# A change to a kernel

A Trainium2 kernel in raw Bass. Each change is traced through the code before it is run; then its result is given, and at the end why.

## The inputs

From the reference program:

~~~python
kernel_name = 'mk_gnn_preln_d2_gnn_r8_1e8d78'
~~~

The reference program's inputs, by name, type and shape:

~~~text
x: float32 [3750, 256]
src: int32 [120000]
dst: int32 [120000]
edge_type_8: int32 [120000]
L0_gnn_conv_weights: float32 [8, 4, 256, 64]
L0_gnn_attn_l: float32 [8, 4, 64]
L0_gnn_attn_r: float32 [8, 4, 64]
L0_gnn_h_bias: float32 [256]
L1_gnn_basis: float32 [4, 256, 256]
L1_gnn_comp: float32 [8, 4]
L1_gnn_loop_w: float32 [256, 256]
L1_gnn_h_bias: float32 [256]
L1_gnn_ln_gamma: float32 [256]
L1_gnn_ln_beta: float32 [256]
~~~

## The kernel

This version passes the check below. Parts that the changes do not touch are left out, as marked.

~~~python
from contextlib import ExitStack
import concourse.bass as bass
import numpy as np
from concourse import mybir
N, E, D, NREL, NH, HD = 3750, 120000, 256, 8, 4, 64
NB = 30
TAIL = N - (NB - 1) * 128
PAIRS = (E + NB * 255) // 256
CH = 2 * PAIRS
G = 32
KT = -(-CH // 128)
PAD = KT * 128 - CH
GROUPS = [(PAD, G - PAD)] + [(k, G) for k in range(G, KT * 128, G)]
SLOTS = E // 128 + NB
TWOS = (SLOTS - NB) // 2 * 2
# ... lines 16 to 23 stand in the diff
ROW0 = D + NH
WIDE = NREL * (ROW0 + NH)
CW = 424
FAR = 1048576.0
NEG = -1e30
CUT = 1e31
BIG = float(2.0**100)
F32, I32, BF16, FR = mybir.dt.float32, mybir.dt.int32, mybir.dt.bfloat16, mybir.dt.float32r
U8 = mybir.dt.uint8
UPPER = -4096
ND = 5
CUTS = 15
SIGNS = 21
TURN = 22
ALU = mybir.AluOpType
ACT = mybir.ActivationFunctionType
AX = mybir.AxisListType.X
VE, SE, SYE = mybir.EngineType.DVE, mybir.EngineType.Activation, mybir.EngineType.SP
def program(nc, x, src, dst, et, w0, al, ar, hb0, basis, comp, loopw, hb1, gam, bet, out):
    tab0 = nc.dram_tensor("tab0", [NB * 128 * NREL, ROW0], F32).ap()
    tab1 = nc.dram_tensor("tab1", [NB * 128 * NREL, D], F32).ap()
    bytes0, bytes1 = (t.rearrange("(o r) f -> o (r f)", o=1).bitcast(U8) for t in (tab0, tab1))
    w1d = [nc.dram_tensor(f"w1d{i}", [128, 2, 2304], F32).ap() for i in range(2)]
    sdst = nc.dram_tensor("sdst", [EP, 1], F32).ap()
    skey = nc.dram_tensor("skey", [EP, 1], F32).ap()
    okey = nc.dram_tensor("okey", [E], F32).ap()
    place = nc.dram_tensor("place", [N, 1], F32).ap()
    dlt = nc.dram_tensor("dlt", [KT * 128, 128], BF16).ap()
    typ = nc.dram_tensor("typ", [KT * 128, 128], BF16).ap()
    qd = nc.dram_tensor("qd", [KT * 128, 127], F32).ap()
    maskd = nc.dram_tensor("maskd", [6, KT, 4, 4, G], F32).ap()
    rtot = nc.dram_tensor("rtot", [ER], F32).ap()
    ctx = ExitStack()
    with ctx:
        def sb(name, shape, dt=F32):
            return ctx.enter_context(nc.sbuf_tensor(name, shape, dt))
        def sem(name):
            return ctx.enter_context(nc.semaphore(name))
        def over(name, shape, dt, at):
            return nc.alloc_sbuf_tensor_at(name, shape, dt, offset=at)[tuple(slice(None) for _ in shape)]
        X = sb("X", [128, NB, D])
        acc_at = nc.sbuf_base
        ACC = sb("ACC", [128, NB * ROW0])
        zx_at = nc.sbuf_base
        ZX = sb("ZX", [128, (2 * G + 2) * ROW0 + 4])[:, 4:(2 * G + 2) * ROW0 + 4]
        z_at = zx_at + 4 * ROW0 + 16
        Z = ZX[:, ROW0:(2 * G + 1) * ROW0]
        FE = Z.rearrange("p (s k f) -> p s k f", s=2, f=ROW0)
        STF = Z[:, 0:2 * NREL * ROW0].rearrange("p (s n) -> p s n", s=2)
        ST = [Z[:, a:a + 2 * NREL * ROW0].rearrange("p (s r f) -> p s r f", s=2, f=ROW0) for a in (0, G * ROW0)]
        z0 = 2 * NREL * ROW0
        W0 = Z[:, z0:z0 + 4096].rearrange("p (c n) -> p c n", c=2)
        BAS = Z[:, z0 + 4096:z0 + 6144].rearrange("p (c b o) -> p c b o", c=2, b=4)
        PRD = Z[:, z0 + 6144:z0 + 8192]
        oh_at = nc.sbuf_base
        OHZ = sb("OHZ", [128, 2 * G * 128])
        OH = OHZ.rearrange("p (s k d) -> p s k d", s=2, d=128)
        ERB = ACC[:, 6656:6656 + NB * 32]
        DLB = OHZ[:, G * 128:].bitcast(BF16).rearrange("p (s k e) -> p s k e", s=2, e=128)
        ALR = (OHZ[:, 4800:6848], Z[:, z0 + 4096:z0 + 6144])
        DN, SN, TN, KN, JN = (OHZ[0:ER, EC * i:EC * (i + 1)] for i in range(5))
        TK = OHZ[:, 4800:5824].rearrange("p (t e) -> p t e", e=128)
        TL = OHZ[:, 5824:6848].rearrange("p (t e) -> p t e", e=128)
        H = OHZ[:, 6848:7360].rearrange("p (s f) -> p s f", s=2)
        H1 = OHZ[:, 6144:6912].rearrange("p (s f) -> p s f", s=3)
        MR = OHZ[0:48, 7360:7872].rearrange("p (g h k) -> p g h k", g=4, h=4)
# ... lines 90 to 100 left out
        before, ident, after = IDX[:, 0:128], IDX[:, 1:129], IDX[:, 2:130]
# ... lines 102 to 304 left out
        s_nmean, s_sq, s_sg, s_first = (sem(f"s_{n}") for n in ("nmean", "sq", "sg", "first"))
# ... lines 306 to 323 left out
        d_fe = [[sem(f"d_fe{i}{j}") for j in range(4)] for i in range(2)]
        d_wj = [sem(f"d_wj{j}") for j in range(4)]
        d_out = sem("d_out")
        d_q = [sem(f"d_q{i}") for i in range(6)]
        d_r = [sem(f"d_r{i}") for i in range(4)]
        s_rk, d_rows = sem("s_rk"), sem("d_rows")
        NG = len(GROUPS)
        full = (NB - 1) * 128
        XS = ((0, 2), (2, 6), (6, 14), (14, 22), (22, NB - 1))
        NORMS = [(0, 2), (2, 6)] + [(a, a + 3) for a in range(6, NB, 3)]
        NPAIR = CH // 2
        NUNIT = len(UNITS)
        FIN = 11
        def x_of(k):
            return next((i for i, (a, b) in enumerate(XS) if k < b), len(XS))
        def norm_of(b):
            return next(i for i, (a, c) in enumerate(NORMS) if b < c) + 1
        def hx_of(layer, b, i):
            return HXA[:, i, b, :] if layer == 0 and b < ND else HX[layer][:, i, b % 2, :]
        def product_no(layer, b, j):
            if layer == 0 and b < ND:
                return 4 * b + j + 1 if j < 4 else 4 * ND + b + 1
            return 5 * b + j + 1 if layer == 0 else 5 * NB + 4 * b + j + 1
        def last_product(layer, b):
            return product_no(layer, b, 4 if layer == 0 else 3)
        def h_of(layer, b):
            return H[:, b % 2, :] if layer == 0 else H1[:, b % 3, :]
        def reuses_hx(layer, b):
            return b > 1 and (layer == 1 or b >= ND + 2)
        def pair_no(g, q):
            return (GROUPS[g][0] - PAD) // 2 + q
        def units_before(k):
            return sum(a < k for a, n in UNITS)
        def units_of(g):
            k0, n = GROUPS1[g]
            return range(units_before(k0), units_before(k0 + n))
        def quarters(g):
            return -(-GROUPS[g][1] // 8)
        def batch_no(g, c):
            return sum(quarters(i) for i in range(g)) + c // 8
        def halves(g):
            return 2 if GROUPS[g][1] > 4 else 1
        def scored(g, half):
            return sum(halves(i) for i in range(g)) + half + 1
        def all_scored(g):
            return scored(g, halves(g) - 1)
        def mask_loads(g):
            return 1 if GROUPS[g][1] == G else 4
        def added_in_turn(g):
            return 0 if GROUPS[g][1] <= 8 else 9 if g == NG - 1 else 4
        def cuts(g):
            return (6, 10, 14) if g == NG - 1 else (5, 8, 11)
        def fetched(g):
            return GROUPS[g][1] - (direct0(g) is not None)
        def landed(layer, g, k):
            if layer == 0:
                return d_fe[g % 2][0], sum(16 * fetched(i) for i in range(g % 2, g + 1, 2))
            before = sum(16 * fetched(i) for i in range(g % 2, NG, 2)) if k == 0 else 0
            return d_fe[g % 2][k], before + sum(16 * (part(i, c) == k) for i in range(g % 2, g + 1, 2) for c in range(GROUPS1[i][1])
                                               if not direct(GROUPS1[i][0] + c))
        def part(g, c):
            return c // 4 if g == len(GROUPS1) - 1 else c // 8
        def direct(k):
            return k in BY_SP or k in BY_ACT
        def place_of(k):
            by = BY_SP if k in BY_SP else BY_ACT
# ... lines 390 to 396 stand in the diff
            a, n = ROW0 * (base0(g) + 1), GROUPS[g][1]
            return ZX[:, a:a + n * ROW0].rearrange("p (k f) -> p k f", f=ROW0)
        def direct_sem(g):
            return d_r[g % 4]
        def direct_uses(g):
            return sum(direct0(i) is not None for i in range(g % 4, g + 1, 4))
        def row_loads0(e, engine, g, first, last):
            k = direct0(g)
            c = GROUPS[g][0] + k
            if g >= 4 and first == 0:
                e.wait_ge(s_pair, pair_no(g - 4, k // 2) + 1)
            for p in range(first, last, 16):
                at = nc.values_load_multi_w_load_instructions(
                    ROWKEY0[c % 128:c % 128 + 1, c // 128 * 128 + p:c // 128 * 128 + p + 16], engines=[engine],
                    min_val=0, max_val=4 * ROW0 * (NB * 128 * NREL - 1), skip_runtime_bounds_check_because=
                    "a key is 8 times a node plus a type, or one of the padding's below 30000, times the bytes of a row")[1]
                for r, v in enumerate(at):
                    e.dma_start(rows0(g)[p + r:p + r + 1, k, :].bitcast(U8), bytes0[:, bass.ds(v, 4 * ROW0)]).then_inc(direct_sem(g), 16)
        def unit_of(k):
            return next(u for u, (a, n) in enumerate(UNITS) if a <= k < a + n)
        def rows_of(g, k):
            c = GROUPS1[g][0] + k
            return QROWS[place_of(c)[0]][:, :] if direct(c) else FE[:, g % 2, k, 0:D]
        def row_loads(e, engine, by, i, first, last):
            c = by[i]
            slot, use = place_of(c)
            if i >= 3 and first == 0:
                e.wait_ge(s_pair, NPAIR + unit_of(by[i - 3]) + 1)
            for p in range(first, last, 16):
                at = nc.values_load_multi_w_load_instructions(
                    ROWKEY[c % 128:c % 128 + 1, c // 128 * 128 + p:c // 128 * 128 + p + 16], engines=[engine],
                    min_val=0, max_val=4 * D * (NB * 128 * NREL - 1), skip_runtime_bounds_check_because=
                    "a key is 8 times a node plus a type, or one of the padding's below 30000, times the bytes of a row")[1]
                for r, v in enumerate(at):
                    e.dma_start(QROWS[slot][p + r:p + r + 1, :].bitcast(U8), bytes1[:, bass.ds(v, 4 * D)]).then_inc(d_q[slot], 16)
        def alone(b):
            return b % 5 in (0, 2)
        def so_far(b, kind):
            return sum(alone(k) == kind for k in range(b + 1))
        class Order:
            def __init__(self, own):
                self.own, self.count, self.past = own, {}, []
            def of(self, s=None):
                s = s or self.own
                self.count[s.num] = n = self.count.get(s.num, 0) + 1
                self.past = [(s, n), *self.past[:1]]
                return s, 1
            def last(self, k=1):
                return self.past[k - 1]
        def head_rows(n):
            return (lambda t: t.rearrange("p (h k) -> p h k", h=4),
                    lambda t: t.rearrange("p (h k) -> p h k", h=4)[:, :, 0],
                    lambda t: t.rearrange("p (h k) -> p h k", h=4)[:, :, n - 1])
        diag = FW, BW, MX, ZR
        cgv, g0, m0, fz, fe, fm = (g4[:, i, :] for i in range(6))
        rings = (6, 7, 1, 0), (6, 7, 1, 2, 3)
        def bank(p):
            return PB[rings[0][p % 4] if p < NPAIR else rings[1][(p - NPAIR) % 5]]
        def features(t, j):
            return t[:, 2 * ROW0 * j:2 * ROW0 * (j + 1)].rearrange("p (r f) -> p r f", f=ROW0)[:, :, 0:D]
        def two(t):
            return t.rearrange("p (r f) -> p r f", f=D)
        def heads(t):
            return t[:, :, 0:NREL * ROW0].rearrange("p c (r f) -> p c r f", f=ROW0)[:, :, :, D:ROW0]
        def stores(layer, b):
            return 16 * (NB // 2 * layer + b // 2 + 2 * layer * (b % 2))
        def by_chunk(t):
# ... lines 464 to 467 left out
        def _(sp):
# ... lines 469 to 502 left out
            for layer in range(2):
                to = (tab0, tab1)[layer].rearrange("(b p r) f -> b p r f", p=128, r=NREL)
                for b in range(NB):
# ... lines 506 to 518 left out
                    if b == NB - 1:
                        sp.wait_ge(s_e0, i + 1)
                        first, second = ((0, 3), (3, 6)) if layer == 0 else ((0, 4), (4, 6))
                        for k, rel in ((1, first), (3 - layer, second)):
# ... lines 523 to 543 left out
                            sp.dma_start(okey.rearrange("(p c) -> p c", c=EC)[p, :], KN[p, :]).then_inc(d_key, 16)
                        sp.wait_ge(s_key, 3)
                        for p in PARTS:
                            sp.dma_start(sdst[0:E, 0].rearrange("(p c) -> p c", c=EC)[p, :], JN[p, :]).then_inc(d_key, 16)
                    if layer == 0 and b == ND + 2:
                        sp.wait_ge(s_pad, 2)
                        sp.dma_start(skey[E:EP, 0].rearrange("(p c) -> p c", p=1), SN[0:1, 0:128]).then_inc(d_key, 16)
                        sp.dma_start(sdst[E:EP, 0].rearrange("(p c) -> p c", p=1), SN[0:1, 128:256]).then_inc(d_key, 16)
                    if layer == 0 and b == TURN:
                        sp.wait_ge(s_loc, 2)
                        sp.dma_start(dlt.rearrange("(t p) e -> p t e", p=128), TLB[:, :, :]).then_inc(d_dlt, 16)
                        sp.wait_ge(s_loc, 3)
                        sp.dma_start(typ.rearrange("(t p) e -> p t e", p=128), TYB[:, :, :]).then_inc(d_typ, 16)
                if layer == 1:
                    break
                sp.wait_ge(s_m, 2)
                sp.dma_start(qd.rearrange("(t p) e -> p t e", p=128), TK[:, :, 0:127]).then_inc(d_qd, 16)
                sp.wait_ge(s_mr, 1)
                sp.dma_start(maskd.rearrange("i t g h k -> (i t) (g h k)"), OHZ[0:48, 7360:7872]).then_inc(d_mk, 16)
                def load_targets(g):
                    k0, n = GROUPS[g]
                    sp.dma_start(DLB[:, g % 2, 0:n, :].rearrange("p k e -> p (k e)"),
                                 dlt[k0:k0 + n, :].rearrange("(o k) e -> o (k e)", o=1).to_broadcast([128, n * 128])
                                 ).then_inc(d_dlb[g % 2], 16)
                def load_types(g):
                    k0, n = GROUPS[g]
                    a = -(-n // 8)
                    sp.dma_start(TY[0:32 * a, g % 2, 0:128 * n // a],
                                 typ[k0:k0 + n, :].rearrange("(a k) e -> a (k e)", a=a).unsqueeze(1).to_broadcast([a, 32, 128 * n // a])
                                 ).then_inc(d_ty[g % 2], 16)
                def load_masks(g):
                    k0, n = GROUPS[g]
                    w = 4 // mask_loads(g)
                    for h in range(0, 4, w):
                        sp.dma_start(MK[:, :, n * h:n * h + n * w],
                                     maskd[:, k0 // 128, k0 % 128 // G, h:h + w, k0 % G:k0 % G + n].rearrange("(o i) h k -> o i (h k)", o=1)).then_inc(d_gm, 16)
                def load_steps(g):
                    k0, n = GROUPS[g]
                    sp.dma_start(QQ[0:4 * n, 1:128],
                                 qd[k0:k0 + n, :].unsqueeze(0).to_broadcast([4, n, 127])).then_inc(d_gq, 16)
                sp.wait_ge(d_dlt, 16)
                sp.wait_ge(s_er, 1)
                load_targets(0)
                sp.wait_ge(d_typ, 16)
                load_types(0)
                sp.wait_ge(d_mk, 16)
                load_masks(0)
                sp.wait_ge(d_qd, 16)
                load_steps(0)
                load_targets(1)
                load_types(1)
                sp.wait_ge(s_mm, 5 * NB)
                sp.wait_ge(s_ev, 3 * NB)
                sp.wait_ge(d_el, 16 * ND)
                sp.wait_ge(d_w1, 64)
                for i in range(2):
                    sp.wait_ge(d_tab[i], 16 * (NB // 2 + 2 * i))
                sp.wait_ge(s_w1p, 2)
                for g in range(NG):
                    if g + 1 < NG:
                        sp.wait_ge(s_z, g + 1)
                        load_masks(g + 1)
                        sp.wait_ge(s_mx, g + 1)
                        load_steps(g + 1)
                    if g + 2 < NG:
                        sp.wait_ge(s_sc, all_scored(g))
# ... lines 610 to 619 stand in the diff
                sp.wait_ge(d_w1, 64)
                sp.wait_ge(d_lws, 32)
                sp.wait_ge(s_pair, pair_no(NG - 2, G // 4))
                sp.dma_start(WX[1].bitcast(F32), w1d[1][:, :, 0:2048]).then_inc(d_wj[1], 16)
                sp.wait_ge(s_pair, pair_no(NG - 1, 0))
                sp.dma_start(WH[1].bitcast(F32), w1d[0][:, :, 0:2048]).then_inc(d_wj[0], 16)
            for i in range(2):
                sp.wait_ge(d_tab[i], 16 * (NB + 4 * i))
            sp.wait_ge(s_rk, 1)
            sp.wait_ge(s_sc, all_scored(NG - 1))
            for i in range(len(BY_SP)):
                row_loads(sp, SYE, BY_SP, i, 0, 128)
            for b in range(4, NB - 1, 5):
                sp.wait_ge(s_ap, so_far(b, True))
                sp.wait_ge(s_pl, so_far(b, False))
                sp.dma_start(out[(b - 4) * 128:(b + 1) * 128, :].rearrange("(b p) f -> p b f", p=128),
                             X[:, b - 4:b + 1, :]).then_inc(d_out, 16)
            sp.wait_ge(s_ap, so_far(NB - 1, True))
            sp.wait_ge(s_pl, so_far(NB - 3, False))
            sp.dma_start(out[25 * 128:28 * 128, :].rearrange("(b p) f -> p b f", p=128), X[:, 25:28, :]).then_inc(d_out, 16)
            sp.wait_ge(s_pl, so_far(NB - 1, False))
            sp.dma_start(out[28 * 128:full, :], X[:, NB - 2, :]).then_inc(d_out, 16)
            sp.dma_start(out[full:N, :], X[0:TAIL, NB - 1, :]).then_inc(d_out, 16)
            sp.wait_ge(d_out, 8 * 16)
        @block.gpsimd
        def _(pool):
            o = Order(o_pool)
            pool.memset(IDX[:, :], 0.0).then_inc(*o.of())
            pool.memset(MX[:, :], 0.0).then_inc(*o.of())
            pool.memset(ZR[:, :], 0.0).then_inc(*o.of())
            pool.memset(ones[:, :], 1.0).then_inc(*o.of())
            pool.memset(zer[:, :], 0.0).then_inc(*o.of())
            pool.memset(QQ[:, :], 0.0).then_inc(*o.of())
            pool.memset(sp4[:, :], 0.0).then_inc(*o.of())
            pool.memset(cnp[:, :], 0.0).then_inc(*o.of())
            pool.iota(iob[:, :], [[1, 128]], base=0, channel_multiplier=0,
                      allow_small_or_imprecise_dtypes=True).then_inc(*o.of())
            pool.iota(io30[:, :], [[1, NB]], base=0, channel_multiplier=0,
                      allow_small_or_imprecise_dtypes=True).then_inc(*o.of())
            pool.iota(key16[:, :], [[32, 4], [1, 4]], base=0, channel_multiplier=0,
                      allow_small_or_imprecise_dtypes=True).then_inc(*o.of())
            pool.iota(kid[:, :], [[128, KT]], base=0, channel_multiplier=1,
                      allow_small_or_imprecise_dtypes=True).then_inc(*o.of())
            pool.wait_ge(*o.last())
            pool.affine_select(out=ident[:, :], in_=ident[:, :], compare_op=ALU.not_equal, fill=1.0,
                               base=0, pattern=[[-1, 128]], channel_multiplier=1).then_inc(*o.of(s_const))
            pool.affine_select(out=MX[:, :], in_=MX[:, :], compare_op=ALU.not_equal, fill=1.0,
                               base=-127, pattern=[[-1, 128]], channel_multiplier=1).then_inc(*o.of())
            pool.affine_select(out=ZR[:, :], in_=ZR[:, :], compare_op=ALU.not_equal, fill=1.0,
                               base=127, pattern=[[-1, 128]], channel_multiplier=1).then_inc(*o.of(s_const))
            for j in range(4):
                pool.wait_ge(d_w[j], 16)
            pool.dma_start(cmp_[:, :], comp.rearrange("(o r) b -> o (r b)", o=1).to_broadcast([128, 32])).then_inc(d_m, 16)
            pool.wait_ge(s_zero, 2)
            pool.dma_start(nxi[0:ER - 1, :], dst[EC:E].rearrange("(p c) -> p c", c=EC)[:, 0:1]).then_inc(d_e[2], 16)
            pool.wait_ge(s_wx, 8)
            for c in range(2):
                pool.wait_ge(d_a[c], 16)
            for i in range(8):
                a, c, u = i // 4, i // 2 % 2, i % 2
                n = slice(1024 * u, 1024 * u + 1024)
                if i > 1:
                    pool.wait_ge(s_fr, i - 1)
                pool.tensor_tensor(PRD[:, n], W0[:, c, n], ALR[a][:, n], ALU.mult).then_inc(*o.of(s_fm))
            pool.wait_ge(d_b, 32)
            pool.wait_ge(d_m, 16)
            pool.wait_ge(s_wh, 8)
            pool.wait_ge(s_fr, 8)
            def relation_weights(c, relations):
                for r in relations:
                    w = (PRD, W0[:, 0, :])[c][:, 256 * r:256 * r + 256]
                    pool.tensor_scalar(w, BAS[:, c, 0, :], cmp_[:, 4 * r:4 * r + 1], None, ALU.mult).then_inc(*o.of())
                    for b in range(1, 4):
                        pool.wait_ge(*o.last())
                        pool.tensor_scalar(MT[:, 512:768], BAS[:, c, b, :], cmp_[:, 4 * r + b:4 * r + b + 1],
                                           None, ALU.mult).then_inc(*o.of())
                        pool.wait_ge(*o.last())
                        pool.tensor_tensor(w, w, MT[:, 512:768], ALU.add).then_inc(
                            *o.of(s_w1p if r == NREL - 1 and b == 3 else None))
            relation_weights(0, range(NREL))
            relation_weights(1, range(5))
            pool.wait_ge(s_flag, 1)
            pool.wait_ge(d_key, 8 * 16)
            pool.wait_ge(d_lws, 32)
            sort_if_needed(pool)
            pool.wait_ge(s_off, 1)
            for t in range(KT):
                at = bass.IndirectOffsetOnAxis(ap=offi[:, t:t + 1], axis=0)
                pool.indirect_dma_start(TD[:, t, :], None, sdst, at).then_inc(d_off, 16)
                pool.indirect_dma_start(TK[:, t, :], None, skey, at).then_inc(d_off, 16)
            pool.wait_ge(d_off, 16 * 2 * KT)
            pool.tensor_scalar(ROWKEY0[:, :].rearrange("p (t e) -> p t e", e=128), TK[:, :, :], 4.0 * ROW0, None, ALU.mult).then_inc(*o.of())
            pool.wait_ge(*o.last())
            relation_weights(1, range(5, NREL))
            def fetch(layer, g, tab, width):
                k0, n = (GROUPS, GROUPS1)[layer][g]
                for k in range(n):
                    if layer == 0 and g >= 2 and k != direct0(g):
                        past = base0(g) + k - base0(g - 2)
                        if past in (0, 8, 16, 24, 28) or k == (direct0(g) == 0):
                            pool.wait_ge(s_pair, min(pair_no(g - 2, past // 2 + 2 if past >= 24 else past // 8 * 4 + 4), pair_no(g - 1, 0)))
                    if layer and k % 8 == 0 and g >= 2:
                        pool.wait_ge(s_pair, NPAIR + units_before(k0 - 2 * G + k + (16 if g == len(GROUPS1) - 1 else 8)))
                    if (layer and direct(k0 + k)) or (layer == 0 and k == direct0(g)):
                        continue
                    at = bass.IndirectOffsetOnAxis(ap=KI[:, k0 + k:k0 + k + 1], axis=0)
                    to = FE[:, g % 2, k, 0:width] if layer else rows0(g)[:, k, :]
                    pool.indirect_dma_start(to, None, tab, at).then_inc(d_fe[g % 2][part(g, k) * layer], 16)
            pool.wait_ge(s_mm, 5 * NB)
            pool.wait_ge(s_ev, 3 * NB)
            pool.wait_ge(s_kt, KT)
            pool.wait_ge(d_el, 16 * ND)
            pool.wait_ge(d_w1, 64)
            for i in range(2):
                pool.wait_ge(d_tab[i], 16 * (NB // 2 + 2 * i))
            for g in range(NG):
                fetch(0, g, tab0, ROW0)
            pool.wait_ge(s_es, NG)
            for t in range(KT):
                at = bass.IndirectOffsetOnAxis(ap=offi1[:, t:t + 1], axis=0)
                pool.indirect_dma_start(TD[:, t, :], None, sdst, at).then_inc(d_off, 16)
                pool.indirect_dma_start(ERM[:, 128 * t:128 * t + 128], None, skey, at).then_inc(d_off, 16)
            pool.wait_ge(d_off, 16 * 4 * KT)
            pool.tensor_tensor(TD[:, :, :], TD[:, :, :], lo1[:, :].unsqueeze(2).to_broadcast([128, KT, 128]),
                               ALU.subtract).then_inc(*o.of(s_loc))
            pool.wait_ge(s_eg, NG)
            pool.tensor_scalar(ROWKEY[:, :], ERM[:, :], 4.0 * D, None, ALU.mult).then_inc(*o.of(s_rk))
            pool.wait_ge(s_kt, KT + 4)
            pool.tensor_copy(KI[:, :], TDF).then_inc(*o.of(s_loc))
            pool.wait_ge(s_mm, 9 * NB)
            pool.wait_ge(s_ev, 6 * NB)
            for i in range(2):
                pool.wait_ge(d_tab[i], 16 * (NB + 4 * i))
            pool.wait_ge(*o.last())
            for g in range(len(GROUPS1)):
                fetch(1, g, tab1, D)
            for b in range(NB):
                if not alone(b):
                    pool.wait_ge(s_first, so_far(b, False))
                    pool.tensor_tensor(X[:, b, :], X[:, b, :], ACC[:, ROW0 * b:ROW0 * b + D], ALU.add).then_inc(*o.of(s_pl))
        @block.vector
        def _(dv):
            o = Order(o_dve)
            dv.memset(X[:, NB - 1, :], 0.0).then_inc(*o.of(s_zero))
            dv.memset(nxi[:, :], 1 << 20).then_inc(*o.of(s_zero))
            dv.wait_ge(s_const, 1)
            dv.tensor_copy(idb[:, :], ident[:, :]).then_inc(*o.of())
            dv.tensor_copy(pid[:, 0:1], kid[:, 0:1]).then_inc(*o.of())
            dv.wait_ge(*o.last())
            dv.tensor_scalar(pid[:, 1:2], pid[:, 0:1], 28, 2, ALU.bitwise_and, ALU.logical_shift_right).then_inc(*o.of())
            dv.wait_ge(*o.last())
            dv.tensor_scalar(pid[:, 0:1], pid[:, 0:1], 99, None, ALU.bitwise_and).then_inc(*o.of())
            dv.wait_ge(*o.last())
            dv.tensor_copy(own[:, :], pid[:, :]).then_inc(*o.of())
            dv.wait_ge(*o.last())
            dv.tensor_scalar(pick[:, :], key16[:, :], own[:, 0:1], None, ALU.is_equal).then_inc(*o.of(s_pick))
            def norm_scale(a, b, no):
                dv.wait_ge(*o.last())
                dv.tensor_scalar(ve[:, a:b], mv[:, a:b, 1], 1e-5, None, ALU.add).then_inc(*o.of(s_ve))
                dv.wait_ge(s_sd, no)
                dv.reciprocal(rs[:, a:b], sd[:, a:b]).then_inc(*o.of())
                dv.wait_ge(*o.last())
                dv.scalar_tensor_tensor(nmr[:, a:b], mv[:, a:b, 0], -1.0, rs[:, a:b], ALU.mult,
                                        ALU.mult).then_inc(*o.of(s_nm))
            def first_stats(k):
                dv.wait_ge(d_x[x_of(k)], 16)
                dv.wait_ge(*o.last(2))
                dv.bn_stats(st6[:, k, :], X[:, k, :]).then_inc(*o.of())
# ... lines 788 to 1087 left out
            for b in range(NB):
# ... lines 1089 to 1105 left out
                elif b == ND - 1:
# ... lines 1107 to 1110 left out
                elif b > 3 and b + 5 < NB:
# ... lines 1112 to 1135 left out
            def load_places(g):
                k0, n = GROUPS[g]
                at = nc.values_load_multi_w_load_instructions(
                    b260[k0 // 128:k0 // 128 + 1, k0 % 128 // 2:(k0 % 128 + n) // 2], engines=[VE],
                    min_val=0, max_val=(NB - 1) * ROW0, skip_runtime_bounds_check_because=
                    "the number of the block is clamped to NB - 1 on the chip")[1]
# ... lines 1142 to 1180 left out
            def attend(g):
                k0, n = GROUPS[g]
                R, s = 4 * n, g % 2
                hk, first, final = head_rows(n)
# ... lines 1185 to 1188 left out
                if direct0(g) is not None:
# ... lines 1190 to 1196 left out
                dv.tensor_tensor(cgv, first(mf), sp4[:, :], ALU.add).then_inc(*o.of())
                dv.wait_ge(*o.last(2))
                dv.tensor_tensor(g0, first(gr), sp4[:, :], ALU.add).then_inc(*o.of())
# ... lines 1200 to 1218 left out
                dv.tensor_tensor(first(L), first(L), g0, ALU.max).then_inc(*o.of())
# ... lines 1220 to 1228 left out
                dv.tensor_copy(first(Fr), cgv).then_inc(*o.of())
# ... lines 1230 to 1233 left out
                dv.tensor_tensor(m0, cgv, first(tb[:, 0:R]), ALU.max).then_inc(*o.of())
# ... lines 1235 to 1241 left out
                dv.tensor_tensor(fz, fz, first(co), ALU.mult).then_inc(*o.of(s_z))
# ... lines 1243 to 1278 left out
            for g in range(NG):
# ... lines 1280 to 1304 left out
                for c in range(8, n, 8):
# ... lines 1306 to 1309 left out
                    elif c == 16:
# ... lines 1311 to 1397 left out
            def stats(first):
                for b in range(first, first + 10):
# ... lines 1400 to 1411 left out
            for first in range(0, NB, 10):
                if first == 0:
                    norm_scale(10, 20, FIN + NB + 1)
                blocks = range(first, first + 10)
# ... lines 1416 to 1427 left out
                if first == 10:
# ... lines 1429 to 1433 left out
        def _(ac):
# ... lines 1435 to 1464 left out
            for layer in range(2):
# ... lines 1466 to 1474 left out
                for j in range(4 if layer == 0 else 0):
                    n = slice(512 * j, 512 * j + 512)
                    for c in range(2):
                        i = 2 * j + c
                        ac.wait_ge(s_wm, i + 1)
                        ac.activation(features(WH[0][:, c, :], j), two(MT[:, 512 * (i % 4):512 * (i % 4) + 512]), ACT.Copy).then_inc(*o.of(s_wh))
                    if j in (0, 2):
                        upper(layer, j // 2)
                for b in range(NB):
                    columns(layer, b, 1)
                    if b + 1 < NB and (b or layer):
                        upper(layer, b + 1)
                    columns(layer, b, 2)
                    columns(layer, b, 3)
                    if layer == 0 and ND <= b < ND + 10:
                        if b == ND:
                            ac.wait_ge(s_fr, 8)
                            ac.wait_ge(s_key, 3)
                        for k in (1 + 2 * (b - ND), 2 + 2 * (b - ND)):
                            ac.wait_ge(*o.last(2))
                            ac.activation(OHZ[0:ER, 4800 + EC * (1 - k % 2):5760 + EC * (1 - k % 2)], JN, ACT.Sign, bias=inc[0:ER, k:k + 1], scale=-1.0,
                                          accum_out=cnp[0:ER, k:k + 1]).then_inc(*o.of(s_sg if k == SIGNS - 1 else None))
                    if layer == 0 and b == 0:
                        root(2, 6, 2)
                    if layer == 0 and b == ND - 1:
                        ac.wait_ge(s_wm, 9)
                        ac.activation(weh[:, :, :].rearrange("p c n -> p (c n)"), MT[:, 0:128], ACT.Copy).then_inc(*o.of(s_wh))
                        up = MT[:, 0:128].rearrange("p (c n) -> p c n", c=2)
                        ac.activation(heads(WH[0]), up[:, :, 0:32].rearrange("p c (r h) -> p c r h", h=4), ACT.Copy).then_inc(*o.of(s_wh))
                        ac.activation(WH[0][:, :, NREL * ROW0:WIDE], up[:, :, 32:64], ACT.Copy).then_inc(*o.of(s_wh))
                    if layer == 1 and b + 2 < NB:
                        root(b + 2, b + 3, FIN + b + 2)
                    if b + 2 < NB:
                        relu(layer, b + 2)
                    if layer == 0 and b >= 3 and b % 3 == 0 and b + 3 < NB:
                        root(b + 3, b + 6, 3 + (b - 3) // 3)
                if layer == 1:
                    break
                def turned(g):
                    d = DLB[:, g % 2, 0:GROUPS[g][1], :].rearrange("p k e -> p (k e)")
                    ac.wait_ge(d_dlb[g % 2], 16 * (g // 2 + 1))
                    ac.activation(d, d, ACT.Abs, bias=kid[:, 0:1], scale=-1.0).then_inc(*o.of())
                    ac.wait_ge(*o.last())
                    ac.activation(d, d, ACT.Relu, bias=ones[:, 0:1], scale=-1.0).then_inc(*o.of(s_tu))
                def stage(g):
                    k0, n = GROUPS[g]
                    at = nc.values_load_multi_w_load_instructions(
                        b32[k0 // 128:k0 // 128 + 1, k0 % 128 // 2:(k0 % 128 + n) // 2], engines=[SE],
                        min_val=0, max_val=(NB - 1) * 32, skip_runtime_bounds_check_because=
                        "the number of the block is clamped to NB - 1 on the chip")[1]
                    if g:
                        ac.wait_ge(s_sc, all_scored(g - 1))
                    for q in range(n // 2):
                        ac.activation(ERG[:, q, :].rearrange("p (i r) -> p i r", i=3), ER3[:, :, bass.ds(at[q], 32)],
                                      ACT.Copy).then_inc(*o.of(s_eg if q == n // 2 - 1 else None))
                turned(0)
                ac.wait_ge(s_er, 1)
                ac.wait_ge(s_blk, 1)
                stage(0)
                ac.wait_ge(s_w1p, 2)
                ac.wait_ge(s_mm, 5 * NB)
                ac.wait_ge(d_el, 16 * ND)
                ac.wait_ge(d_w1, 64)
                for i in range(2):
                    ac.wait_ge(d_tab[i], 16 * (NB // 2 + 2 * i))
                for g in range(NG):
# ... lines 1541 to 1558 stand in the diff
                    ac.activation(EX[0:R, :], ZR[0:R, :], ACT.Exp).then_inc(*o.of(s_xr))
                ac.activation(sm[:, 0, 0:1], ones[:, 0:1], ACT.Sqrt).then_inc(*o.of())
                ac.wait_ge(s_oh, batch_no(NG - 1, G))
                for i in range(2):
                    ac.wait_ge(s_pt, KT + i + 1)
                    ac.activation(DL[:, 512 * i:512 * i + 512], PB[2 + i][:, :], ACT.Copy).then_inc(*o.of(s_kt))
            def own_rows(b):
                if b:
                    ac.wait_ge(s_tr, 2 * NB + b)
                ac.activation(ERM[:, 0:256], X[:, b, :], ACT.Relu, bias=nmr[:, b:b + 1], scale=rs[:, b:b + 1]).then_inc(*o.of(s_h))
            ac.wait_ge(s_pt, KT + 4)
            ac.wait_ge(s_rk, 1)
            own_rows(0)
            for i in range(2):
                ac.wait_ge(d_tab[i], 16 * (NB + 4 * i))
            ac.wait_ge(s_sc, all_scored(NG - 1))
            ac.wait_ge(s_ef, NG)
            row_loads(ac, SE, BY_ACT, 0, 0, 128)
            for b in range(NB):
                ac.wait_ge(s_hm, 2 * NB + b + 1)
                if b:
                    ac.wait_ge(s_mm, 9 * NB + b)
# ... lines 1581 to 1587 stand in the diff
            ac.wait_ge(s_add, NPAIR + NUNIT)
            for b in range(NB):
                a = ACC[:, ROW0 * b:ROW0 * b + D]
                if b < 20:
                    ac.activation(a, a, ACT.Gelu).then_inc(*o.of(s_ge))
                else:
                    ac.activation(a, a, ACT.Gelu, accum_out=sm[:, 0, b:b + 1]).then_inc(*o.of(s_ge))
            def scaled(first):
                ac.wait_ge(s_nm, FIN + NB + first // 10)
                for b in range(first, first + 10):
                    a = ACC[:, ROW0 * b:ROW0 * b + D]
                    if not alone(b):
                        ac.activation(a, a, ACT.Identity, bias=nmr[:, b:b + 1], scale=rs[:, b:b + 1]).then_inc(*o.of(s_id))
            def taken(first):
                for b in range(first, first + 10):
                    if alone(b):
                        i = so_far(b, True) - 1
                        ac.wait_ge(s_wt, NG + i + 1)
                        ac.activation(X[:, b, :], PB[1 + i % 4][:, 0:D], ACT.Copy).then_inc(*o.of(s_ap))
            root(0, 10, FIN + NB)
            root(10, 20, FIN + NB + 1)
            scaled(0)
            ac.wait_ge(s_nmean, 1)
            for b in range(20, NB):
                if b >= 22:
                    ac.wait_ge(s_sq, b - 21)
                ac.activation(H0[:, b % 2, :], ACC[:, ROW0 * b:ROW0 * b + D], ACT.Square, bias=sm[:, 1, b:b + 1],
                              accum_out=mv[:, b, 1:2]).then_inc(*o.of(s_sq))
            taken(0)
            scaled(10)
            taken(10)
            root(20, NB, FIN + NB + 2)
            scaled(20)
            taken(20)
        @block.tensor
        def _(pe):
            def flip(layer, b):
                s, i = b % 2, NB * layer + b
                pe.wait_ge(s_h, i + 1)
                if b > 1:
                    pe.wait_ge(s_lo, i - 1)
                pe.transpose(PB[6 + s][:, 0:128], h_of(layer, b)[:, 0:128], ident[:, :])
                pe.transpose(PB[6 + s][:, 128:256], h_of(layer, b)[:, 128:256], ident[:, :]).then_inc(s_tr, 1)
            def product(upper, lower, to, parts):
                for i, hx in enumerate((upper, lower)):
                    for c in range(2):
                        for u in range(2 - i):
                            last = pe.matmul(to, hx[:, 128 * c:128 * c + 128], parts[u](c),
                                             start=(i == 0 and c == 0 and u == 0), stop=(i == 1 and c == 1))
                last.then_inc(s_mm, 1)
            def columns(layer, b, j):
                i = NB * layer + b
                if b == 0 and layer == 0:
                    pe.wait_ge(s_wh, 2 * j + 2)
                    pe.wait_ge(s_wx, 2 * j + 2)
                if b == 0 and layer == 1 and j > 1:
                    pe.wait_ge(s_kt, KT + j - 1)
                if b == 0 and layer == 1 and j == 0:
                    pe.wait_ge(d_wj[0], 16)
                    pe.wait_ge(d_wj[1], 16)
                if b == ND and layer == 0 and j == 0:
                    pe.wait_ge(s_wh, 11)
                    pe.wait_ge(s_wx, 11)
                if j == 0:
                    pe.wait_ge(s_hi, i + 1)
                    pe.wait_ge(s_lo, i + 1)
                if b and j == 0:
                    pe.wait_ge(s_e0, i)
                elif j == 4:
                    pe.wait_ge(s_tl, b)
                elif b:
# ... lines 1659 to 1662 left out
                elif b < ND:
# ... lines 1664 to 1690 left out
            for b in range(NB):
# ... lines 1692 to 1699 left out
                elif b == ND - 1:
# ... lines 1701 to 1870 left out
~~~

## The check

Each version is built for the chip and then run in the instruction-level simulator with its race detector on. The run must end, and the outputs must be finite and agree with the reference within bounds. A version can fail by a data race, a semaphore race, a deadlock, NaN or inf, wrong values, a read of memory that it has not written, or a refusal by the build. The simulator fills memory that was never written with NaN and refuses most reads of bytes that still belong to an earlier tile.

## Change 1, to the kernel above

~~~diff
--- before.py
+++ after.py
@@ -16,8 +16,8 @@
 GROUPS1 = [(k, min(G, SLOTS - k)) for k in range(0, SLOTS, G)]
 UNITS = [(k, 2) for k in range(0, TWOS, 2)] + [(k, 1) for k in range(TWOS, SLOTS)]
 ENT = 2 * NB + 1
-BY_SP = [47 * j + 46 for j in range(20)]
-BY_ACT = [52 * j + 50 for j in range(18)]
+BY_SP = [88 * j + 84 for j in range(11)]
+BY_ACT = [90 * j + 60 for j in range(10)]
 ER, EC = 125, 960
 PARTS = (slice(0, 112), slice(112, ER))
 EP = E + 128
@@ -390,7 +390,7 @@
             i = by.index(k)
             return 3 * (by is BY_ACT) + i % 3, i // 3
         def direct0(g):
-            return None if g < 3 else (0, 31, 31, 0)[g % 4]
+            return 31 if g > 3 and g % 4 == 2 else None
         def base0(g):
             return (-1 if g else 0, 33, 0, 32)[g % 4]
         def rows0(g):
@@ -610,10 +610,9 @@
                         load_targets(g + 2)
                         sp.wait_ge(s_ty, all_scored(g))
                         load_types(g + 2)
-                    if g % 2 and g + 3 < NG:
-                        row_loads0(sp, SYE, g + 3, 0, 64)
-                    elif g and g % 2 == 0 and g + 2 < NG:
-                        row_loads0(sp, SYE, g + 2, 64, 128)
+                    for ahead, first, last in ((3, 0, 48), (2, 48, 96), (1, 96, 128)):
+                        if g + ahead < NG and direct0(g + ahead) is not None:
+                            row_loads0(sp, SYE, g + ahead, first, last)
                 sp.wait_ge(s_fx, NG)
                 for i, t in enumerate((hb0, hb1, gam, bet)):
                     sp.dma_start(rows[:, i, :], t.rearrange("(o n) -> o n", o=1).to_broadcast([128, D])).then_inc(d_rows, 16)
@@ -1541,18 +1540,8 @@
                     k0, n = GROUPS[g]
                     R = 4 * n
                     if g + 1 < NG:
-                        if g % 2 and g > 1:
-                            row_loads0(ac, SE, g, 112, 128)
-                        elif g % 2 == 0 and g > 1:
-                            row_loads0(ac, SE, g + 1, 48, 64)
                         turned(g + 1)
                         stage(g + 1)
-                        if g % 2 and g + 2 < NG:
-                            row_loads0(ac, SE, g + 2, 0, 48)
-                        elif g % 2 == 0 and g > 1:
-                            row_loads0(ac, SE, g + 1, 64, 112)
-                    elif g % 2:
-                        row_loads0(ac, SE, g, 112, 128)
                     ac.wait_ge(s_z, g + 1)
                     ac.activation(fe, fz, ACT.Exp).then_inc(*o.of(s_fx))
                     ac.wait_ge(s_zr, g + 1)
@@ -1581,7 +1570,7 @@
                 ac.activation(HXL[:, 0, :], ERM[:, 256:512], ACT.Copy).then_inc(*o.of(s_hi))
                 if b + 1 < NB:
                     own_rows(b + 1)
-                for n in range(8 + 5 * b, min(13 + 5 * b, 8 * len(BY_ACT))):
+                for n in range(8 + 3 * b, min(11 + 3 * b, 8 * len(BY_ACT))):
                     row_loads(ac, SE, BY_ACT, n // 8, n % 8 * 16, n % 8 * 16 + 16)
             ac.activation(sm[:, 0, 0:1], ones[:, 0:1], ACT.Gelu).then_inc(*o.of())
             ac.wait_ge(s_tl, 3 * NB)
~~~

### Trace

1. Hunks in order. (a) `BY_SP` becomes 84, 172, ..., 964 (11 chunks) and `BY_ACT` becomes 60, 150, ..., 870 (10 chunks); this touches `QROWS`, `d_q`, `d_fe` and `ROWKEY`. (b) `direct0(g)` is 31 only for g = 6, 10, ..., 30 and otherwise None; this touches `fetched`, `landed`, `d_r`, `rows0` and the Pool's `fetch`. (c) SP issues rows 0:48, 48:96 and 96:128 of a direct chunk three, two and one groups ahead. (d) ACT loses all its `row_loads0` calls. (e) ACT issues three pieces of 16 rows per block in layer 1 instead of five.

2. Constants: PAIRS = 127650 // 256 = 498, CH = 996, KT = 8, PAD = 28. `GROUPS` is (28, 4) plus 31 groups of 32, so NG = 32. SLOTS = 967 and TWOS = 936. There are 468 + 31 = 499 units, and the last entry of `GROUPS1` is (960, 7).

3. Hunk (a), range and overlap. The largest index is 964, below 967. 88j + 84 = 90k + 60 needs j = 12 modulo 45, and j stops at 10, so no chunk is in both lists. 964 lies in the last group at c = 4, where `part` gives 4 // 4 = 1. `fetch` skips it, and `landed` leaves it out through `not direct(...)`, so both counts drop together. Row 964 % 128 = 68 and columns 896:1024 of `ROWKEY` stay inside it.

4. Hunk (e), coverage. 8 * 10 = 80 pieces; `row_loads(ac, SE, BY_ACT, 0, 0, 128)` issues 0 to 7. b = 0 issues 8, 9, 10; b = 23 issues 77, 78, 79; b = 24 has an empty range. Every piece goes out once.

5. Hunk (e), can ACT stall PE? At i = 3, n = 24 falls in b = 5 and waits for chunk 60, unit 30, so block 6's product must not precede unit 30 on PE. At i = 9, n = 72 falls in b = 21 and waits for chunk 600, unit 300. The passing version waited for unit 51 in b = 4, for unit 285 in b = 19 and for unit 311 in b = 20. Those demands are stricter for the same blocks. The middle case i = 6 (b = 13, unit 165) is covered by the old b = 12, unit 181. PE's exact interleaving is left out, but these comparisons rest on it being unchanged.

6. The other direction: chunk 870 (unit 435) has its last piece in b = 23, and the old code needed b = 23 before unit 415. Chunk 150 (unit 75) needs b = 2, where the old code had b = 3 before unit 77. Lateness gives no cycle.

7. Hunk (b), private positions. `base0` puts groups with g % 4 = 0, 1, 2, 3 at positions -1..30, 33..64, 0..31 and 32..63. Position 31 belongs only to groups with remainder 2, so group 6 chunk 31 collides only with group 2 chunk 31. The wait `pair_no(g - 4, k // 2) + 1` covers pair 15 of group 2. The bytes are safe.

8. Hunk (c), coverage and order. For group 6 the calls come at g = 3 (0:48), g = 4 (48:96) and g = 5 (96:128); for group 30 at 27, 28 and 29. Only the first call waits on `s_pair`, and the others follow it on SP, which issues each DMA after that wait. `ROWKEY0` is ordered by `sp.wait_ge(s_w1p, 2)`, since the Pool waits for its write before the second increment.

9. Could SP at g = 5 be held by something after attend(6)'s wait on the direct row? It waits for `s_z` 6, `s_mx` 6 and `all_scored(5)`. ACT waits for `all_scored(5)` in `stage(6)` before it forms `fe` of group 5, so scoring 5 comes earlier. The makers of `s_ty` and `s_mx` are left out. The old code already took the `s_pair` wait for group 6 at g = 3. No cycle shows.

10. `direct_uses(6)` sums i = 2, 6 and gives 1, on `d_r[2]` with 128 * 16 = 2048 increments. All now come from SP, so the count holds.

11. Hunk (b), rows handed back to the Pool: chunk 0 of groups with remainder 0 and 3, and chunk 31 of remainder 1. For remainder 1, k = 27 has past = 28 and waits for `pair_no(g - 2, 16)`; k = 31 follows on the same queue. That closes position 64, whose earlier user is group g - 4.

12. For remainder 0 and 3, past = k - 1. At k = 0 past is -1, and `k == (direct0(g) == 0)` is 0 == False, so the wait is taken. Its value is `past // 8 * 4 + 4` = -1 * 4 + 4 = 0, so only `s_pair >= pair_no(g - 2, 0)`. For the bytes this suffices: position -1 or 32 was last read by group g - 4.

13. Is it enough for the semaphore? The DMA increments `d_fe[g % 2][0]`, which group g - 2 also uses. `landed(0, g - 2)` is an exact running total, and the consumer of group g - 2 waits for it. The new threshold says only that group g - 3 is finished. Previously the first Pool row was k = 1, past = 0, with threshold `pair_no(g - 2, 4)`: four pairs of group g - 2 were complete, so its landed wait had passed.

14. By hand at g = 3: `direct0(3)` was 0 and is None now. Group 1 is waited for at 16 * 32 = 512 on `d_fe[1][0]`. Every row of group 2 waits for at most `pair_no(1, 0)` = 2, and row (3, 0) waits for max 2 as well. Group 0 has n = 4, so `for c in range(8, n, 8)` is empty and its two pairs can end without that loop. If attend(1) follows group 0's one-hots, the increments of (3, 0) may arrive before all 32 rows of group 1 have landed and take `d_fe[1][0]` to 512 early. The Trainium skill's DMA page warns of exactly this: DMAs in flight that share one semaphore can fill one another's counts.

15. Could other Pool waits order it? fetch(1) has none, fetch(2) needs 2, and the `s_mm`, `s_ev` and `d_tab` waits come before all groups. At g = 4, row 0 waits for `pair_no(2, 0)` = 18, the end of group 1, while `d_fe[0][0]` serves group 2. The pattern repeats for every remainder 0 and 3. Whether DVE always passes the landed wait of group g - 2 before the last one-hot of g - 3 is in lines left out.

16. Hunk (d), removed waits: ACT's `s_pair` waits go too. In the loop over groups its printed writes `fe`, `EX`, `DLB` and `ERG` keep `s_z`, `s_zr`, `d_dlb` and `s_sc`; part of the other lines is left out.

17. Weighing: indices, coverage and byte reuse hold. The weak place is chunk 0 of group 3, fetched on a shared counting semaphore one group too early, with the printed wait not covering the earlier group's landed wait. Unless a hidden DVE order covers it, a semaphore race is forecast at group 3, ahead of any wrong value.

Verdict before the run: it fails with a semaphore race (chance of passing: 45 in 100).

### Result

The version failed with a semaphore race.

~~~text
SemaphoreRace: Pool (I-8728) increments semaphore 233:d_fe10 from 512 to 528 and is not ordered after DVE (I-15836)'s wait for it >= 512, which can be met by Pool (I-8530) (incremented it to 16), Pool (I-8533) (incremented it to 32), Pool (I-8536) (incremented it to 48), Pool (I-8539) (incremented it to 64), Pool (I-8542) (incremented it to 80), Pool (I-8545) (incremented it to 96), Pool (I-8548) (incremented it to 112), Pool (I-8551) (incremented it to 128), Pool (I-8554) (incremented it to 144), Pool (I-8557) (incremented it to 160), Pool (I-8560) (incremented it to 176), Pool (I-8563) (incremented it to 192), Pool (I-8566) (incremented it to 208), Pool (I-8569) (incremented it to 224), Pool (I-8572) (incremented it to 240), Pool (I-8575) (incremented it to 256), Pool (I-8578) (incremented it to 272), Pool (I-8581) (incremented it to 288), Pool (I-8584) (incremented it to 304), Pool (I
~~~

## Trying a fix

Steps 12 to 14 found it: Pool's increment of `d_fe10` from 512 to 528 fits row (3, 0), admitted at `s_pair` 2 while DVE waits for group 1's 512. A repair must give `k = 0` of remainders 0 and 3 `k = 1`'s threshold, 6 at group 3.

~~~diff
--- before.py
+++ after.py
@@ -715,5 +715,5 @@
                 for k in range(n):
                     if layer == 0 and g >= 2 and k != direct0(g):
-                        past = base0(g) + k - base0(g - 2)
+                        past = max(0, base0(g) + k - base0(g - 2))
                         if past in (0, 8, 16, 24, 28) or k == (direct0(g) == 0):
                             pool.wait_ge(s_pair, min(pair_no(g - 2, past // 2 + 2 if past >= 24 else past // 8 * 4 + 4), pair_no(g - 1, 0)))
~~~

Only `past = -1` changes, so chunk 0 of groups 3, 4, 7, 8 and so on now waits for four pairs of group g - 2, the threshold that admitted the first Pool row in the passing version. Chunk 1 already waited for it on the same queue, so no new cycle should arise, and no count changes. The remaining risk is a second fault that this one hid, such as an order lost with the removed ACT waits. Chance of passing: 85 in 100.

The patched version passed the check.

The run confirms that chunk 0's threshold closes the reported race and that no further fault shows in the simulator; the patched version was not run on a chip. The patch cures the fault and gives up only that row's earlier start. In the paragraph above the patch, "A repair must give" is too strong: a semaphore of its own for that row would also do. ACT's removed waits were not tested alone.

## Why change 1 failed

Among equal DMA increments such as these, one that a `>=` wait does not count is safe only when it is ordered after that wait, or after the increments that the wait counts; this is the check's rule. Before the change chunk 0 of these groups counted on `d_r[g % 4]`, apart from `d_fe`, and Pool's first row, `k = 1`, came after four finished pairs of group g - 2, which lie behind its landed wait. The DVE lines with that wait are left out; the two passing runs bear this order out.

On a chip, the count could fill early while a row of group 1 is incomplete, and stale rows could be read. Group 2's 32 DMAs between make this less likely but order nothing.

The trace in hindsight. The forecast was right and by the real cause. Steps 12 to 14 decided it, and recounted, their arithmetic holds.

Step 7 is false in a detail: "g % 4 = 0 ... at positions -1..30" omits group 0, which has `base0(0)` = 0 and 4 chunks, so 0..3. Step 12 has a like slip: "last read by group g - 4" holds from group 7 on, since no group used position 32 before group 3 or position -1 before group 4. Step 5's "stricter for the same blocks" is false as worded: the old waits that it names stand in blocks 4, 19 and 20, not in 5 and 21, and unit 285 does not cover unit 300. Unit 51 in block 4 and unit 311 in block 20 still cover the new waits for units 30 and 300. The verdict depends on none of these.

Steps 14 and 15 left the DVE order open because those lines are left out; the message settles that no such order exists for group 3. Whether group 4 has a like fault is not shown by the message. Steps 5, 9 and 16 also leaned on left-out lines. The patched version passed with the SP schedule of step 9 unchanged, so no deadlock arises there in the simulator.

To carry over. When a row moves onto a shared running-count semaphore, evaluate its throttle wait at the first index, negative offsets included. Check that it orders the row after the earlier group's landed wait, or after the increments which that wait counts, beyond showing that the bytes are free.
